# Nine-phase attention, expert and low-rank network over sixteen 128-row tiles

A Trainium2 kernel in raw Bass, and a series of changes to it. Each change is traced through the code, then its result is given.

The kernel keeps sixteen 128-row tiles in `x_res` and works on them in four groups of four, `with eng.Fori(0, G) as g`, once per phase. Phase 0 runs a tail; each later phase runs a body (one-head attention, many-head attention, experts or a low-rank layer) and, for phases below 9, a tail. In the tail the vector engine normalizes a group into `xnG` with the help of a power from the Pool engine, the tensor engine transposes it into `bank[7]`, and the scalar engine copies it into `xnT` for the next phase. `xnG` and `bank[7]` are single buffers reused by every group. Counted semaphores order the engines: `xn_ready`, `xnt_psum` and `xnT_ready` pass the tail along, and a `Chain` orders the vector engine's own dependent instructions.

## The inputs

The reference program's inputs, by name, type and shape:

~~~text
x: float32 [16, 128, 128]
ctx_1024: float32 [16, 77, 128]
mask_BxSxS2_ik0: int32 [16, 128, 77]
mask_BxS2_bk0: bool [16, 77]
L0_xattn_W: float32 [128, 128]
L0_xattn_b: float32 [128]
L0_ffn_Wg: float32 [128, 8]
L0_ffn_bg: float32 [8]
L0_ffn_W1: float32 [8, 128, 128]
L0_ffn_b1: float32 [8, 128]
L0_ffn_W2: float32 [8, 128, 128]
L0_ffn_b2: float32 [8, 128]
L1_xattn_Wq: float32 [1024, 128]
L1_xattn_bq: float32 [1024]
L1_xattn_Wk: float32 [1024, 128]
L1_xattn_bk: float32 [1024]
L1_xattn_Wv: float32 [1024, 128]
L1_xattn_bv: float32 [1024]
L1_xattn_Wo: float32 [128, 1024]
L1_ffn_Wr: float32 [8, 128]
L1_ffn_br: float32 [8]
L1_ffn_W1: float32 [8, 512, 128]
L1_ffn_b1: float32 [8, 512]
L1_ffn_W2: float32 [8, 128, 512]
L1_ffn_b2: float32 [8, 128]
L1_ffn_ln_w: float32 [128]
L1_ffn_ln_b: float32 [128]
L2_xattn_Wq: float32 [128, 128]
L2_xattn_bq: float32 [128]
L2_xattn_Wk: float32 [128, 128]
L2_xattn_bk: float32 [128]
L2_xattn_Wv: float32 [128, 128]
L2_xattn_bv: float32 [128]
L2_ffn_U1: float32 [128, 32]
L2_ffn_V1: float32 [32, 512]
L2_ffn_b1: float32 [512]
L2_ffn_U2: float32 [512, 32]
L2_ffn_V2: float32 [32, 128]
L2_ffn_b2: float32 [128]
L3_xattn_kv_gate: float32 []
L3_xattn_gamma_media: float32 [128]
L3_xattn_beta_media: float32 [128]
L3_xattn_gamma_lat: float32 [128]
L3_xattn_beta_lat: float32 [128]
L3_xattn_Wq: float32 [128, 512]
L3_xattn_Wk: float32 [128, 512]
L3_xattn_Wv: float32 [128, 512]
L3_xattn_Wout: float32 [512, 128]
L3_ffn_ln1_g: float32 [128]
L3_ffn_ln1_b: float32 [128]
L3_ffn_ln2_g: float32 [128]
L3_ffn_ln2_b: float32 [128]
L3_ffn_wq: float32 [128, 128]
L3_ffn_bq: float32 [128]
L3_ffn_wk: float32 [128, 128]
L3_ffn_bk: float32 [128]
L3_ffn_wv: float32 [128, 128]
L3_ffn_bv: float32 [128]
L3_ffn_wo: float32 [128, 128]
L3_ffn_bo: float32 [128]
L3_ffn_gate_w: float32 [128, 8]
L3_ffn_gate_b: float32 [8]
L3_ffn_w1: float32 [8, 128, 512]
L3_ffn_b1: float32 [8, 512]
L3_ffn_w2: float32 [8, 512, 128]
L3_ffn_b2: float32 [8, 128]
~~~

## The kernel

This version passes the check below. Parts that the changes do not touch are left out, as marked.

~~~python
from contextlib import ExitStack
import numpy as np
import concourse.bass as bass
from concourse import mybir
F32 = mybir.dt.float32
I32 = mybir.dt.int32
U8 = mybir.dt.uint8
ALU = mybir.AluOpType
ACT = mybir.ActivationFunctionType
AX = mybir.AxisListType
P = 128
T = 16
J = 4
G = T // J
GT = J * P
KC = 77
E = 8
F = 512
FC = F // P
H1, D1 = 16, 64
C1 = H1 * D1 // P
H3, D3 = 8, 64
C3 = H3 * D3 // P
K3 = KC + P
HS, DS = 16, 8
RANK = 32
EPS = 1e-5
EPS_POST = 1e-12
NEG0 = -1000000.0
NEG3 = -1e30
STOP = 9
W_SMALL = [("ident", P), ("headmask", HS), ("l0_w", P), ("l0_b", 1), ("f0_wg", E), ("f0_bg", 1), ("f0_b1", E),
           ("f0_b2", P), ("l1_bq", C1), ("l1_bk", C1), ("f1_wr", E), ("f1_br", 1), ("f1_b1", E * FC), ("f1_b2", P),
           ("l2_wq", P), ("l2_bq", 1), ("l2_wk", P), ("l2_bk", 1), ("l2_wv", P),
           ("f2_u1", RANK), ("f2_v1", F), ("f2_b1", FC), ("f2_u2", FC * RANK), ("f2_v2", P),
           ("l3_gm", 1), ("l3_bm", 1), ("l3_gl", 1), ("l3_bl", 1), ("l3_gate", 1),
           ("s_g1", 1), ("s_b1", 1), ("s_g2", 1), ("s_b2", 1), ("s_wq", P), ("s_bq", 1), ("s_wk", P), ("s_bk", 1),
           ("s_wv", P), ("s_wo", P), ("f3_wg", E), ("f3_bg", 1), ("f3_b1", E * FC), ("f3_b2", P)]
W_ROWS = [("l1_bv", H1 * D1), ("f1_lnw", P), ("f1_lnb", P), ("l2_bv", P), ("f2_b2", P), ("s_bv", P), ("s_bo", P)]
def columns(table):
    at, out = 0, {}
    for name, width in table:
        out[name] = (at, at + width)
        at += width
    return out, at
SMALL, N_SMALL = columns(W_SMALL)
ROWS, N_ROWS = columns(W_ROWS)
class Chain:
    def __init__(self, eng, sem):
        self.eng, self.sem, self.n = eng, sem, 0
    def link(self, ins):
        ins.then_inc(self.sem, 1)
        self.n += 1
    def after(self):
        self.eng.wait_ge(self.sem, self.n)
    def restart(self):
        self.after()
        self.eng.sem_clear(self.sem)
        self.n = 0
def build(nc, x_d, ctx_d, ctxT_d, mask0_d, mask3_d, small_d, rows_d, f0_d, l1_d, f1_d, l3_d, f3_d, out_d):
    with ExitStack() as ctx:
        def sb(name, shape, dt=F32):
            return ctx.enter_context(nc.sbuf_tensor(name, shape, dt))
        def sem(name):
            return ctx.enter_context(nc.semaphore(name))
# ... lines 66 to 105 left out
        psum = ctx.enter_context(nc.psum_tensor("psum", [P, 8 * 512], F32))
        bank = [psum[:, i * 512:(i + 1) * 512] for i in range(8)]
        def W(name, rows_=P):
            a, b = SMALL[name]
            return small[0:rows_, a:b]
        def R(name):
            a, b = ROWS[name]
            return rows[:, a:b]
# ... lines 114 to 119 left out
        out_done = sem("out_done")
        consts_ready = sem("consts_ready")
        dve_order = sem("dve_order")
        pool_order = sem("pool_order")
        var_ready, rstd_ready = sem("var_ready"), sem("rstd_ready")
        xn_ready, xnt_psum, xnT_ready = sem("xn_ready"), sem("xnt_psum"), sem("xnT_ready")
        x_final = sem("x_final")
        madd_ready = sem("madd_ready")
        LN_PER = [1, 1, 1, 1, 2, 1, 2, 2, 1]
        LN_BASE = [G * sum(LN_PER[:i]) for i in range(len(LN_PER) + 1)]
        def toks(t, n=P):
            return bass.ds(t * n, n)
        def grp(t):
            return t.rearrange("p (j d) -> p j d", j=J)
        block = ctx.enter_context(nc.Block())
        def ln_dve(dve, ch, src, dst, eps, n, used=None):
            for j in range(J):
                ch.link(dve.bn_stats(st[:, j, :], src[:, j, :]))
            ch.after()
            for j in range(J):
                ch.link(dve.bn_aggr(mv[:, j, :], st[:, j, :]))
            ch.after()
            dve.tensor_scalar(ve[:, :], mv[:, :, 1], eps, None, ALU.add).then_inc(var_ready, 1)
            dve.wait_ge(rstd_ready, n + 1)
            if used is not None:
                dve.wait_ge(xnt_psum, used)
            for j in range(J):
                ch.link(dve.tensor_scalar(dst[:, j, :], src[:, j, :], mv[:, j, 0:1], rstd[:, j:j + 1],
                                          ALU.subtract, ALU.mult))
            ch.after()
        def ln_pool(pool, n):
            pool.wait_ge(var_ready, n + 1)
            pool.tensor_tensor(rstd[:, :], ve[:, :], mhalf[:, :], ALU.pow).then_inc(rstd_ready, 1)
        def tail_dve(dve, ch, p, g):
            x_g = grp(x_res[:, toks(g, GT)])
            xl_g = grp(xl_res[:, toks(g, GT)])
            n = LN_BASE[p] + g * LN_PER[p]
            used = G * p + g + 1
            if p in (6, 7):
                ln_dve(dve, ch, x_g, xl_g, EPS, n)
                ln_dve(dve, ch, xl_g, grp(xnG[:, :]), EPS, n + 1, used)
            elif p == 8:
                ln_dve(dve, ch, xl_g, grp(xnG[:, :]), EPS, n, used)
            else:
                ln_dve(dve, ch, x_g, grp(xnG[:, :]), EPS, n + LN_PER[p] - 1, used)
            if p == 3:
                ch.link(dve.tensor_copy(xl_res[:, toks(g, GT)], xnG[:, :]))
                ch.after()
            dve.sem_inc(xn_ready, 1)
        def tail_pool(pool, p, g):
            for i in range(LN_PER[p]):
                ln_pool(pool, LN_BASE[p] + g * LN_PER[p] + i)
        def tail_pe(pe, p, g):
            pe.wait_ge(xn_ready, G * p + g + 1)
            pe.wait_ge(xnT_ready, G * p + g + 1)
            for j in range(J):
                ins = pe.transpose(bank[7][:, j * P:(j + 1) * P], xnG[:, j * P:(j + 1) * P], ident)
            ins.then_inc(xnt_psum, 1)
        def tail_act(act, p, g):
            act.wait_ge(xnt_psum, G * p + g + 2)
            gain = {6: "l3_gl", 7: "s_g1", 8: "s_g2"}.get(p)
            if gain:
                shift = {6: "l3_bl", 7: "s_b1", 8: "s_b2"}[p]
                ins = act.activation(xnT[:, toks(g, GT)], bank[7][:, :], ACT.Identity, bias=W(shift), scale=W(gain))
            else:
                ins = act.copy(xnT[:, toks(g, GT)], bank[7][:, :])
            ins.then_inc(xnT_ready, 1)
        def enter_phase(eng, p):
            eng.wait_ge(xnT_ready, G * (p + 1) + 1)
        class OneHead:
            def __init__(s, tag, p):
                s.tag, s.p = tag, p
                s.q_psum, s.q_ready = sem(f"{tag}_q_psum"), sem(f"{tag}_q_ready")
                s.k_psum, s.k_ready = sem(f"{tag}_k_psum"), sem(f"{tag}_k_ready")
                s.v_psum, s.v_ready = sem(f"{tag}_v_psum"), sem(f"{tag}_v_ready")
                s.s_psum, s.shift_ready, s.exp_ready = sem(f"{tag}_s_psum"), sem(f"{tag}_shift_ready"), sem(f"{tag}_exp_ready")
                s.pt_psum, s.pt_ready, s.o_psum = sem(f"{tag}_pt_psum"), sem(f"{tag}_pt_ready"), sem(f"{tag}_o_psum")
                s.ct_ready = sem(f"{tag}_ct_ready")
        A0 = OneHead("l0", 0)
        A2 = OneHead("l2", 4)
        qT1 = big[:, 0:GT]
        def vrow(t, n):
            return ctx_sb[:, bass.ds(t * (P + 1), n)]
        def onehead_pe(pe, A, g):
            first = A is A0
            rhs = xnT[:, toks(g, GT)]
            pe.matmul(bank[0][:, :], W("l0_w") if first else W("l2_wq"), rhs, start=True, stop=True).then_inc(A.q_psum, 1)
            if not first:
                pe.wait_ge(A.ct_ready, g + 1)
                pe.matmul(bank[2][:, 0:J * KC], W("l2_wk"), ctxTg[:, :], start=True, stop=True).then_inc(A.k_psum, 1)
                for j in range(J):
                    ins = pe.matmul(bank[3][0:KC, j * P:(j + 1) * P], ctxTg[:, j * KC:(j + 1) * KC], W("l2_wv"),
                                    start=True, stop=True)
                ins.then_inc(A.v_psum, 1)
                pe.wait_ge(A.k_ready, g + 1)
            pe.wait_ge(A.q_ready, g + 1)
            for j in range(J):
                keys = ctxT_sb[:, bass.ds((g * J + j) * KC, KC)] if first else kT[:, j * KC:(j + 1) * KC]
                ins = pe.matmul(bank[1][:, j * KC:(j + 1) * KC], qT1[:, j * P:(j + 1) * P], keys, start=True, stop=True)
            ins.then_inc(A.s_psum, 1)
            pe.wait_ge(A.exp_ready, g + 1)
            for j in range(J):
                ins = pe.transpose(bank[4][0:KC, j * P:(j + 1) * P], ebuf[:, j * KC:(j + 1) * KC], ident)
            ins.then_inc(A.pt_psum, 1)
            pe.wait_ge(A.pt_ready, g + 1)
            if not first:
                pe.wait_ge(A.v_ready, g + 1)
            for j in range(J):
                vals = ctx_sb[0:KC, bass.ds((g * J + j) * (P + 1), P + 1)] if first else kv[0:KC, j * (P + 1):(j + 1) * (P + 1)]
                ins = pe.matmul(bank[5 + j // 2][:, (j % 2) * 256:(j % 2) * 256 + P + 1], pT[0:KC, j * P:(j + 1) * P], vals,
                                start=True, stop=True)
            ins.then_inc(A.o_psum, 1)
        def onehead_act(act, A, g):
            first = A is A0
            act.wait_ge(A.q_psum, g + 1)
            act.activation(qT1, bank[0][:, :], ACT.Identity, bias=W("l0_b") if first else W("l2_bq")).then_inc(A.q_ready, 1)
            if not first:
                act.wait_ge(A.k_psum, g + 1)
                act.activation(kT[:, 0:J * KC], bank[2][:, 0:J * KC], ACT.Identity, bias=W("l2_bk")).then_inc(A.k_ready, 1)
            act.wait_ge(A.shift_ready, g + 1)
            act.activation(ebuf[:, 0:J * KC], madd[:, :] if first else tmp[:, 0:J * KC], ACT.Exp,
                           scale=1.0 if first else float(P) ** -0.5).then_inc(A.exp_ready, 1)
            act.wait_ge(A.pt_psum, g + 1)
            act.copy(pT[0:KC, 0:GT], bank[4][0:KC, :]).then_inc(A.pt_ready, 1)
        def onehead_dve(dve, ch, A, g):
            first = A is A0
            if not first:
                dve.wait_ge(A.v_psum, g + 1)
                vals = kv[0:KC, 0:J * (P + 1)].rearrange("p (j d) -> p j d", j=J)
                ch.link(dve.memset(vals[:, :, P:P + 1], 1.0))
                dve.tensor_tensor(vals[:, :, 0:P], grp(bank[3][0:KC, :]),
                                  R("l2_bv")[0:KC, None, :].to_broadcast((KC, J, P)), ALU.add).then_inc(A.v_ready, 1)
            dve.wait_ge(A.s_psum, g + 1)
            s_ps = bank[1][:, 0:J * KC]
            if first:
# ... lines 255 to 264 left out
            dst = (madd[:, :] if first else tmp[:, 0:J * KC]).rearrange("p (j k) -> p j k", j=J)
            dve.tensor_tensor(dst, src, mx[:, 0:J, None].to_broadcast((P, J, KC)), ALU.subtract).then_inc(A.shift_ready, 1)
            dve.wait_ge(A.o_psum, g + 1)
            for i in range(2):
                o = bank[5 + i][:, :].rearrange("p (j d) -> p j d", j=2)
# ... lines 270 to 276 left out
        def onehead_pool(pool, A, g):
            if A is A2:
                pool.wait_ge(ct_used, g + 1)
                pool.tensor_copy(ctxTg[:, :], ctxT_sb[:, bass.ds(g * J * KC, J * KC)]).then_inc(A.ct_ready, 1)
        gl_psum, gl_ready, g_psum, cw_ready = sem("gl_psum"), sem("gl_ready"), sem("g_psum"), sem("cw_ready")
        gap_ready, gexp_ready = sem("gap_ready"), sem("gexp_ready")
        h_psum, hT_ready, y_psum, y_used = sem("h_psum"), sem("hT_ready"), sem("y_psum"), sem("y_used")
        cwg_ready, cwt_psum, cwT_ready = sem("cwg_ready"), sem("cwt_psum"), sem("cwT_ready")
        H_BANKS, Y_BANKS = 4, 2
        class Experts:
            def __init__(s, k, p, fc, func, w, wg, bg, b1, b2, top):
                s.k, s.p, s.fc, s.func, s.w, s.wg, s.bg, s.b1, s.b2, s.top = k, p, fc, func, w, wg, bg, b1, b2, top
            def w1(s, e, c):
                return s.w[:, (e * s.fc + c) * P:(e * s.fc + c + 1) * P]
            def w2(s, e, c):
                at = E * s.fc + e * s.fc + c
                return s.w[:, at * P:(at + 1) * P]
# ... lines 294 to 296 left out
        HT_BASE = {0: H_BANKS, 1: H_BANKS + G * E, 2: H_BANKS + G * E + G * E * FC}
        YJ = E + 1
        def route_pe(pe, M):
            for g in range(G):
                pe.matmul(bank[4 + g][0:E, :], W(M.wg), xnT[:, g * GT:(g + 1) * GT], start=True, stop=True).then_inc(gl_psum, 1)
            pe.wait_ge(gl_ready, G * (M.k + 1))
            for t in range(T):
                ins = pe.transpose(bank[4][:, t * E:(t + 1) * E], gT_sb[:, t * P:(t + 1) * P], ident[0:E, 0:E])
            ins.then_inc(g_psum, 1)
        def route_act(act, M):
            for g in range(G):
                act.wait_ge(gl_psum, G * M.k + g + 1)
                act.activation(gT_sb[:, g * GT:(g + 1) * GT], bank[4 + g][0:E, :], ACT.Identity,
                               bias=W(M.bg, E)).then_inc(gl_ready, 1)
        def route_dve(dve, ch, M):
            def te(t):
                return t[:, :].rearrange("p (t e) -> p t e", t=T)
            def wide(v):
                return v[:, :, None].to_broadcast((P, T, E))
            def first_of_greatest(src, hot, top, scratch, at):
                ch.link(dve.tensor_reduce(top[:, :], te(src), AX.X, ALU.max))
                ch.after()
                ch.link(dve.tensor_tensor(te(scratch), te(src), wide(top), ALU.is_ge))
                ch.after()
                ch.link(dve.tensor_tensor(te(scratch), te(scratch), te(rank8), ALU.mult))
                ch.after()
                ch.link(dve.tensor_reduce(at[:, :], te(scratch), AX.X, ALU.max))
                ch.after()
                ch.link(dve.tensor_tensor(te(hot), te(scratch), wide(at), ALU.is_equal))
                ch.after()
# ... lines 327 to 331 left out
            else:
# ... lines 333 to 347 left out
                ch.after()
                ch.link(dve.tensor_tensor(cw[:, :], rt[2][:, :], rt[3][:, :], ALU.add))
                ch.after()
            ch.restart()
        def route_pool(pool):
            pool.wait_ge(gap_ready, 1)
            pool.tensor_tensor(rv[3][:, :], euler[:, :], rv[2][:, :], ALU.pow).then_inc(gexp_ready, 1)
        def experts_pe(pe, M, g):
            rhs = xnT[:, toks(g, GT)]
            n = E * M.fc
            def hidden(e):
                for c in range(M.fc):
                    k = e * M.fc + c
                    pe.wait_ge(hT_ready, HT_BASE[M.k] + g * n + k - H_BANKS + 1)
                    pe.matmul(bank[k % H_BANKS][:, :], M.w1(e, c), rhs, start=True, stop=True).then_inc(h_psum, 1)
            def y_job(i):
                pe.wait_ge(y_used, Y_BANKS + G * YJ * M.k + g * YJ + (i - 1 if i else 0))
                return bank[5 + i % 2]
            def biases():
                y = y_job(0)
                pe.wait_ge(cwT_ready, G * M.k + g + 1)
                for j in range(J):
                    ins = pe.matmul(y[:, j * P:(j + 1) * P], cwT[:, j * P:(j + 1) * P], W(M.b2, E), start=True, stop=True)
                ins.then_inc(y_psum, 1)
            def out(e):
                y = y_job(e + 1)
                pe.wait_ge(hT_ready, HT_BASE[M.k] + g * n + (e + 1) * M.fc)
                for j in range(J):
                    for c in range(M.fc):
                        at = ((e % 2) * M.fc + c) * GT + j * P
                        ins = pe.matmul(y[:, j * P:(j + 1) * P], big[:, at:at + P], M.w2(e, c),
                                        start=(c == 0), stop=(c == M.fc - 1))
                ins.then_inc(y_psum, 1)
            hidden(0)
            pe.wait_ge(cwg_ready, G * M.k + g + 1)
            if M is not M3:
                pe.wait_ge(xnT_ready, G * (M.p + 1) + g + 1)
            for j in range(J):
                ins = pe.transpose(bank[7][0:E, j * P:(j + 1) * P], cwg[:, j * E:(j + 1) * E], ident)
            ins.then_inc(cwt_psum, 1)
            hidden(1)
            biases()
            for e in range(E):
                out(e)
                if e + 2 < E:
                    hidden(e + 2)
        def experts_act(act, M, g):
            n = E * M.fc
            def hidden(e):
                for c in range(M.fc):
                    k = e * M.fc + c
                    act.wait_ge(h_psum, HT_BASE[M.k] - H_BANKS + g * n + k + 1)
                    if c == 0:
                        act.wait_ge(y_psum, Y_BANKS + G * YJ * M.k + g * YJ + (e if e >= 2 else e - 1))
                    at = ((e % 2) * M.fc + c) * GT
                    act.activation(big[:, at:at + GT], bank[k % H_BANKS][:, :], M.func,
                                   bias=W(M.b1)[:, k:k + 1]).then_inc(hT_ready, 1)
            hidden(0)
            act.wait_ge(cwt_psum, G * M.k + g + 2)
            act.copy(cwT[:, :], bank[7][0:E, :]).then_inc(cwT_ready, 1)
            for e in range(1, E):
                hidden(e)
        def experts_dve(dve, ch, M, g):
            dve.wait_ge(cwt_psum, G * M.k + g + 1)
# ... lines 412 to 446 left out
        NJ = 2 * J
        class Heads:
            def __init__(s, k, p, nh, d, nk, scale, wo):
                s.k, s.p, s.nh, s.d, s.nk, s.scale, s.wo = k, p, nh, d, nk, scale, wo
                s.jh = nh // 2
                s.sl = s.jh // 2
                s.ob = 2 if s.jh * (d + 1) > 512 else 1
                s.oc = nh * d // P
        HL1 = Heads(0, 2, H1, D1, KC, D1 ** -0.5, lambda c: w16_sb[:, 3072 + c * P:3072 + (c + 1) * P])
        HL3 = Heads(1, 6, H3, D3, K3, D3 ** -0.5, lambda c: w16_sb[:, 1536 + c * P:1536 + (c + 1) * P])
        HLS = Heads(2, 7, HS, DS, P, DS ** -0.5, lambda c: W("s_wo"))
        def banked(A, ap, width):
            return ap.rearrange("p (b r) -> p b r", b=2)[:, :, 0:A.sl * width].rearrange("p b (s k) -> p b s k", s=A.sl)
        def e_slot(A, i):
            return ebuf[:, (i % 2) * 1024:(i % 2) * 1024 + A.jh * A.nk]
        def e_head(A, i, u):
            at = (i % 2) * 1024 + ((u % 2) * A.sl + u // 2) * A.nk
            return ebuf[:, at:at + A.nk]
        def o_cols(A, u):
            w = A.d + 1
            if A.ob == 2:
                return bank[6 + u % 2][:, (u // 2) * w:(u // 2) * w + w]
            at = ((u % 2) * A.sl + u // 2) * w
            return bank[6][:, at:at + w]
        def heads_pe(pe, A, g):
            nb = NJ * (G * A.k + g)
            tb = J * (G * A.k + g)
            def scores(i):
# ... lines 475 to 477 left out
                for u in range(A.jh):
# ... lines 479 to 489 left out
                    ins = pe.matmul(out, lhsT, rhs, start=True, stop=True)
                ins.then_inc(s_psum, 1)
            def turn(i):
                pe.wait_ge(exp_ready, nb + i + 1)
                if i >= 4 and i % 2 == 0:
                    pe.wait_ge(w_used, tb + (i - 4) // 2 + 1)
                if i:
                    pe.wait_ge(pt_ready, nb + i)
                for u in range(A.jh):
                    e = e_head(A, i, u)
                    if A is HL3:
                        pe.transpose(bank[4][0:KC, u * P:(u + 1) * P], e[:, 0:KC], ident)
                        ins = pe.transpose(bank[5][:, u * P:(u + 1) * P], e[:, KC:K3], ident)
                    else:
                        ins = pe.transpose(bank[4 + u // 4][0:A.nk, (u % 4) * P:(u % 4 + 1) * P], e, ident)
                ins.then_inc(pt_psum, 1)
            def weigh(i):
                j, hh = i // 2, i % 2
                pe.wait_ge(pt_ready, nb + i + 1)
                if i:
                    pe.wait_ge(o_ready, nb + i)
                for u in range(A.jh):
                    h = hh * A.jh + u
                    w = A.d + 1
                    slot = (i % 2) * 1024
                    if A is HL3:
                        at = (j * H3 + h) * w
                        pe.matmul(o_cols(A, u), pT[0:KC, slot + u * P:slot + (u + 1) * P], kv[0:KC, at:at + w],
                                  start=True, stop=False)
                        at += J * H3 * w
                        ins = pe.matmul(o_cols(A, u), pT[:, slot + 512 + u * P:slot + 512 + (u + 1) * P], kv[:, at:at + w],
                                        start=False, stop=True)
                    else:
                        at = (j * A.nh + h) * w
                        ins = pe.matmul(o_cols(A, u), pT[0:A.nk, slot + u * P:slot + (u + 1) * P], kv[0:A.nk, at:at + w],
                                        start=True, stop=True)
                ins.then_inc(o_psum, 1)
            def turn_out(t):
                pe.wait_ge(o_ready, nb + 2 * t + 2)
                for c in range(A.oc):
                    ins = pe.transpose(bank[6 + c // 4][:, (c % 4) * P:(c % 4 + 1) * P], ob[:, c * P:(c + 1) * P], ident)
                ins.then_inc(ot_psum, 1)
            def project(t):
                pe.wait_ge(ot_ready, tb + t + 1)
                pe.wait_ge(pt_ready, nb + min(2 * t + 4, NJ))
                for c in range(A.oc):
                    ins = pe.matmul(bank[4][:, 0:P], oT[:, c * P:(c + 1) * P], A.wo(c), start=(c == 0), stop=(c == A.oc - 1))
                ins.then_inc(w_psum, 1)
            scores(0)
            scores(1)
            for i in range(NJ + 2):
                if i < NJ:
                    turn(i)
                if 1 <= i <= NJ:
                    if i >= 3 and i % 2 == 1:
                        pe.wait_ge(ot_ready, tb + (i - 3) // 2 + 1)
                    weigh(i - 1)
                if i + 2 < NJ:
                    scores(i + 2)
                if i % 2 == 0 and i >= 2:
                    turn_out((i - 2) // 2)
                if i % 2 == 1 and i >= 3:
                    project((i - 3) // 2)
            pe.wait_ge(w_used, tb + J)
        def heads_act(act, A, g):
            nb = NJ * (G * A.k + g)
            tb = J * (G * A.k + g)
            def exps(i):
                act.wait_ge(shift_ready, nb + i + 1)
                act.activation(e_slot(A, i), e_slot(A, i), ACT.Exp, scale=A.scale).then_inc(exp_ready, 1)
            def turned(i):
                slot = (i % 2) * 1024
                act.wait_ge(pt_psum, nb + i + 1)
                if i >= 2:
                    act.wait_ge(o_psum, nb + i - 1)
                if A is HL3:
                    act.copy(pT[0:KC, slot:slot + 512], bank[4][0:KC, :])
                    act.copy(pT[:, slot + 512:slot + 1024], bank[5][:, :]).then_inc(pt_ready, 1)
                else:
                    act.copy(pT[0:A.nk, slot:slot + A.jh * P], psum[0:A.nk, 4 * 512:4 * 512 + A.jh * P]).then_inc(pt_ready, 1)
            exps(0)
            exps(1)
            for i in range(NJ + 1):
                if i < NJ:
                    turned(i)
                if i + 2 < NJ:
                    exps(i + 2)
                if i % 2 == 0 and i >= 2:
                    t = (i - 2) // 2
                    act.wait_ge(ot_psum, tb + t + 1)
                    if t:
                        act.wait_ge(w_psum, tb + t)
                    act.copy(oT[:, 0:A.oc * P], psum[:, 6 * 512:6 * 512 + A.oc * P]).then_inc(ot_ready, 1)
        def heads_dve(dve, ch, A, g):
            nb = NJ * (G * A.k + g)
            tb = J * (G * A.k + g)
            def shift(i):
                dve.wait_ge(s_psum, nb + i + 1)
                if i >= 2:
                    dve.wait_ge(pt_psum, nb + i - 1)
                b = 2 * (i % 2) * 512
                s = banked(A, psum[:, b:b + 1024], A.nk)
                if A is HL3:
                    m = mask3_f[:, bass.ds((g * J + i // 2) * KC, KC)]
                    ch.link(dve.tensor_tensor(s[:, :, :, 0:KC], s[:, :, :, 0:KC],
                                              m[:, None, None, :].to_broadcast((P, 2, A.sl, KC)), ALU.add))
                    ch.after()
                top = mx[:, (i % 2) * 8:(i % 2) * 8 + A.jh].rearrange("p (b s) -> p b s", b=2)
                ch.link(dve.tensor_reduce(top, s, AX.X, ALU.max))
                ch.after()
                dst = e_slot(A, i).rearrange("p (b s k) -> p b s k", b=2, s=A.sl)
                dve.tensor_tensor(dst, s, top[:, :, :, None].to_broadcast((P, 2, A.sl, A.nk)),
                                  ALU.subtract).then_inc(shift_ready, 1)
            def norm(i):
                dve.wait_ge(o_psum, nb + i + 1)
                if i % 2 == 0 and i >= 2:
                    dve.wait_ge(ot_psum, tb + i // 2)
                w = A.d + 1
                if A.ob == 2:
                    o = psum[:, 6 * 512:8 * 512].rearrange("p (b r) -> p b r", b=2)[:, :, 0:A.sl * w]
                    o = o.rearrange("p b (s d) -> p b s d", s=A.sl)
                else:
                    o = bank[6][:, 0:A.jh * w].rearrange("p (b s d) -> p b s d", b=2, s=A.sl)
                r = rs[:, 0:A.jh].rearrange("p (b s) -> p b s", b=2)
                ch.link(dve.reciprocal(r[:, :, :, None], o[:, :, :, A.d:w]))
                ch.after()
                at = (i % 2) * A.jh * A.d
                dst = ob[:, at:at + A.jh * A.d].rearrange("p (s b d) -> p b s d", b=2, s=A.sl)
                dve.tensor_tensor(dst, o[:, :, :, 0:A.d], r[:, :, :, None].to_broadcast((P, 2, A.sl, A.d)),
                                  ALU.mult).then_inc(o_ready, 1)
            def add_x(t):
                dve.wait_ge(w_psum, tb + t + 1)
                res = xl_res if A is HLS else x_res
                x_t = res[:, toks(g * J + t)]
                dve.tensor_tensor(x_t, bank[4][:, 0:P], x_t, ALU.add).then_inc(w_used, 1)
            shift(0)
            shift(1)
            for i in range(NJ + 2):
# ... lines 628 to 631 left out
                if i % 2 == 1 and i >= 3:
                    add_x((i - 3) // 2)
            dve.wait_ge(w_used, tb + J)
            if A is HLS:
                xl_g = grp(xl_res[:, toks(g, GT)])
# ... lines 637 to 641 left out
        NV = 2 * J
        def l1_front_pe(pe, g):
            pe.wait_ge(l1_ct_ready, g + 1)
            for c in range(C1):
# ... lines 646 to 651 left out
                i = c
                pe.wait_ge(l1_v_ready, g * NV + i + 1)
                pe.matmul(bank[4 + i % 2][0:KC, :], ctxTg[:, (i // 2) * KC:(i // 2 + 1) * KC],
                          w16_sb[:, 2048 + (i % 2) * 512:2048 + (i % 2 + 1) * 512],
                          start=True, stop=True).then_inc(l1_v_psum, 1)
            pe.wait_ge(l1_q_ready, (g + 1) * C1 + 2)
            pe.wait_ge(l1_k_ready, (g + 1) * C1 + 2)
            pe.wait_ge(l1_v_ready, (g + 1) * NV + 2)
        def l1_front_act(act, g):
            for c in range(C1):
                act.wait_ge(l1_q_psum, g * C1 + c + 1)
                act.activation(big[:, c * GT:(c + 1) * GT], bank[c % 2][:, :], ACT.Identity,
                               bias=W("l1_bq")[:, c:c + 1]).then_inc(l1_q_ready, 1)
                act.wait_ge(l1_k_psum, g * C1 + c + 1)
                act.activation(kT[:, c * J * KC:(c + 1) * J * KC], bank[2 + c % 2][:, 0:J * KC], ACT.Identity,
                               bias=W("l1_bk")[:, c:c + 1]).then_inc(l1_k_ready, 1)
        def l1_front_dve(dve, ch, g):
            v = kv[0:KC, :].rearrange("p (j h d) -> p j h d", j=J, h=H1)
            dve.wait_ge(l1_v_psum, g * NV + 1)
            for j in range(J):
                ch.link(dve.memset(v[:, j, :, D1:D1 + 1], 1.0))
            ch.after()
            for i in range(NV):
                dve.wait_ge(l1_v_psum, g * NV + i + 1)
                a = (i % 2) * 8
                dve.tensor_tensor(v[:, i // 2, a:a + 8, 0:D1], bank[4 + i % 2][0:KC, :].rearrange("p (h d) -> p h d", h=8),
                                  R("l1_bv")[0:KC, a * D1:(a + 8) * D1].rearrange("p (h d) -> p h d", h=8),
                                  ALU.add).then_inc(l1_v_ready, 1)
        def l1_front_pool(pool, g):
            pool.wait_ge(ctl1_used, g + 1)
            pool.tensor_copy(ctxTg[:, :], ctxT_sb[:, bass.ds(g * J * KC, J * KC)]).then_inc(l1_ct_ready, 1)
        ctl1_used = sem("ctl1_used")
        lr_p_psum, lr_p_ready, lr_h_psum, lr_h_ready = sem("lr_p_psum"), sem("lr_p_ready"), sem("lr_h_psum"), sem("lr_h_ready")
        lr_q_psum, lr_q_ready, lr_o_psum = sem("lr_q_psum"), sem("lr_q_ready"), sem("lr_o_psum")
        def lowrank_pe(pe, g):
            pe.matmul(bank[0][0:RANK, :], W("f2_u1"), xnT[:, toks(g, GT)], start=True, stop=True).then_inc(lr_p_psum, 1)
            pe.wait_ge(lr_p_ready, g + 1)
            for c in range(FC):
                pe.matmul(bank[1 + c][:, :], W("f2_v1", RANK)[:, c * P:(c + 1) * P], kT[0:RANK, 0:GT],
                          start=True, stop=True).then_inc(lr_h_psum, 1)
            for c in range(FC):
                pe.wait_ge(lr_h_ready, g * FC + c + 1)
                ins = pe.matmul(bank[5][0:RANK, :], W("f2_u2")[:, c * RANK:(c + 1) * RANK], big[:, c * GT:(c + 1) * GT],
                                start=(c == 0), stop=(c == FC - 1))
            ins.then_inc(lr_q_psum, 1)
# ... lines 697 to 701 left out
        def lowrank_act(act, g):
            act.wait_ge(lr_p_psum, g + 1)
            act.copy(kT[0:RANK, 0:GT], bank[0][0:RANK, :]).then_inc(lr_p_ready, 1)
            for c in range(FC):
                act.wait_ge(lr_h_psum, g * FC + c + 1)
                act.activation(big[:, c * GT:(c + 1) * GT], bank[1 + c][:, :], ACT.Gelu_apprx_tanh,
                               bias=W("f2_b1")[:, c:c + 1]).then_inc(lr_h_ready, 1)
            act.wait_ge(lr_q_psum, g + 1)
            act.copy(kT[0:RANK, GT:2 * GT], bank[5][0:RANK, :]).then_inc(lr_q_ready, 1)
        def lowrank_dve(dve, ch, g):
            x_g = x_res[:, toks(g, GT)]
            dve.wait_ge(lr_o_psum, g + 1)
            ch.link(dve.tensor_tensor(x_g, bank[6][:, :], x_g, ALU.add))
            ch.after()
            ch.link(dve.tensor_tensor(grp(x_g), grp(x_g), R("f2_b2")[:, None, :].to_broadcast((P, J, P)), ALU.add))
            ch.after()
# ... lines 718 to 722 left out
        def l3_front_dve(dve, ch, g):
            dve.wait_ge(xnT_ready, G * 7 + 1)
            dve.wait_ge(s_psum, NJ * (G + g))
            dve.wait_ge(xnt_psum, G * 7 + 1 + g)
            dve.tensor_scalar(latG, xnT[:, toks(g, GT)], W("l3_gate"), None, ALU.mult).then_inc(l3_lg_ready, 1)
            src = ctx_sb[:, bass.ds(g * J * (P + 1), J * (P + 1))].rearrange("p (j d) -> p j d", j=J)
            for j in range(J):
# ... lines 730 to 733 left out
            ch.after()
            dve.tensor_scalar(ve[:, :], mv[:, :, 1], EPS, None, ALU.add).then_inc(cvar_ready, 1)
            dve.wait_ge(crstd_ready, g + 1)
            for j in range(J):
# ... lines 738 to 756 left out
        def l3_front_pool(pool, g):
            pool.wait_ge(cvar_ready, g + 1)
            pool.tensor_tensor(rstd[:, :], ve[:, :], mhalf[:, :], ALU.pow).then_inc(crstd_ready, 1)
# ... lines 760 to 788 left out
        def l3_front_act(act, g):
            for c in range(C3):
                act.wait_ge(l3_q_psum, g * C3 + c + 1)
                act.copy(big[:, c * GT:(c + 1) * GT], bank[c][:, :]).then_inc(l3_q_ready, 1)
            act.wait_ge(l3_cn_psum, g + 1)
            act.activation(ctxTg[:, :], bank[4][:, 0:J * KC], ACT.Identity, bias=W("l3_bm"), scale=W("l3_gm")).then_inc(l3_ct_ready, 1)
            for c in range(C3):
                dst = kT[:, c * J * K3:(c + 1) * J * K3].rearrange("p (j k) -> p j k", j=J)
                for half, (a, n) in enumerate(((0, KC), (KC, P))):
                    act.wait_ge(l3_k_psum, g * NK3 + 2 * c + half + 1)
                    act.copy(dst[:, :, a:a + n],
                             bank[(2 * c + half) % 4][:, 0:J * n].rearrange("p (j k) -> p j k", j=J)).then_inc(l3_k_ready, 1)
# ... lines 801 to 803 left out
        def ls_front_pool(pool, g):
            pool.wait_ge(xnT_ready, G * 8 + 1)
            pool.wait_ge(s_psum, NJ * (2 * G + g))
            pool.tensor_copy(kT[:, 2 * GT:3 * GT], xnT[:, toks(g, GT)]).then_inc(ls_h_ready, 1)
            pool.wait_ge(ls_k_ready, g + 1)
            for j in range(J):
                if j >= 2:
                    pool.wait_ge(s_psum, NJ * (2 * G + g) + 2 * (j - 1))
                dst = big[:, (j % 2) * 2048:(j % 2 + 1) * 2048].rearrange("p (h k) -> p h k", h=HS)
                pool.tensor_tensor(dst, kT[:, None, j * P:(j + 1) * P].to_broadcast((P, HS, P)),
                                   W("headmask")[:, :, None].to_broadcast((P, HS, P)), ALU.mult).then_inc(kx_ready, 1)
        def ls_front_pe(pe, g):
            rhs = xnT[:, toks(g, GT)]
            pe.matmul(bank[0][:, :], W("s_wk"), rhs, start=True, stop=True).then_inc(ls_k_psum, 1)
            pe.matmul(bank[1][:, :], W("s_wq"), rhs, start=True, stop=True).then_inc(ls_q_psum, 1)
            pe.wait_ge(ls_h_ready, g + 1)
            for j in range(J):
                ins = pe.matmul(bank[2][:, j * P:(j + 1) * P], kT[:, 2 * GT + j * P:2 * GT + (j + 1) * P], W("s_wv"),
                                start=True, stop=True)
            ins.then_inc(ls_v_psum, 1)
            pe.wait_ge(ls_q_ready, g + 1)
            pe.wait_ge(ls_v_ready, g + 1)
        def ls_front_act(act, g):
            act.wait_ge(ls_k_psum, g + 1)
            act.activation(kT[:, 0:GT], bank[0][:, :], ACT.Identity, bias=W("s_bk")).then_inc(ls_k_ready, 1)
            act.wait_ge(ls_q_psum, g + 1)
            act.activation(kT[:, GT:2 * GT], bank[1][:, :], ACT.Identity, bias=W("s_bq")).then_inc(ls_q_ready, 1)
        def ls_front_dve(dve, ch, g):
            dve.wait_ge(ls_v_psum, g + 1)
            w = DS + 1
            v = kv[:, 0:J * HS * w].rearrange("p (j h d) -> p (j h) d", j=J, h=HS)
            ch.link(dve.memset(v[:, :, DS:w], 1.0))
            ch.after()
            for j in range(J):
                vj = kv[:, j * HS * w:(j + 1) * HS * w].rearrange("p (h d) -> p h d", h=HS)
                ch.link(dve.tensor_tensor(vj[:, :, 0:DS], bank[2][:, j * P:(j + 1) * P].rearrange("p (h d) -> p h d", h=HS),
                                          R("s_bv").rearrange("p (h d) -> p h d", h=HS), ALU.add))
            ch.after()
            dve.sem_inc(ls_v_ready, 1)
        def groups(eng, body):
            with eng.Fori(0, G) as g:
                body(g)
        def by_tile(t):
            return t.rearrange("p (t d) -> p t d", t=T)
        @block.sync
        def _(sp):
# ... lines 850 to 855 left out
            sp.dma_start(by_tile(ctx_sb[:, :])[:, :, 0:P], ctx_d.rearrange("t k d -> k t d")).then_inc(in_ctx, 16)
            sp.dma_start(rows[:, :], rows_d.to_broadcast((P, N_ROWS))).then_inc(in_rows, 16)
            sp.dma_start(mask3_sb[:, :], mask3_d.to_broadcast((P, T * KC))).then_inc(in_mask3, 16)
            sp.dma_start(f0_sb[:, :], f0_d).then_inc(in_f0, 16)
            sp.dma_start(w16_sb[:, :], l1_d).then_inc(in_w16, 16)
# ... lines 861 to 870 left out
        def run(eng, n, body):
            if STOP >= n:
                groups(eng, body)
        @block.gpsimd
        def _(pool):
# ... lines 876 to 882 left out
            pool.wait_ge(in_masks, 16)
            pool.tensor_scalar(unmask_f, mask0_sb[:, :], -1.0, 1.0, ALU.mult, ALU.add).then_inc(madd_ready, 1)
            pool.wait_ge(in_mask3, 16)
            pool.tensor_scalar(mask3_f[:, :], mask3_sb[:, :], NEG3, None, ALU.mult).then_inc(madd_ready, 1)
            groups(pool, lambda g: tail_pool(pool, 0, g))
            def copy_l1(g):
                l1_front_pool(pool, g)
                tail_pool(pool, 3, g)
            def copy_l2(g):
                onehead_pool(pool, A2, g)
                tail_pool(pool, 5, g)
            def l3(g):
                l3_front_pool(pool, g)
                tail_pool(pool, 7, g)
            def ls(g):
                ls_front_pool(pool, g)
                tail_pool(pool, 8, g)
# ... lines 900 to 910 left out
        def _(dve):
# ... lines 912 to 918 left out
            ch.restart()
            dve.wait_ge(madd_ready, 2)
            dve.wait_ge(in_rows, 16)
            def phase(p, body):
                def whole(g):
                    body(g)
                    if p < 9:
                        tail_dve(dve, ch, p, g)
                    ch.restart()
                run(dve, p, whole)
            def last(g):
                experts_dve(dve, ch, M3, g)
                dve.sem_inc(x_final, 1)
# ... lines 932 to 956 left out
            def phase(p, body):
                def whole(g):
                    body(g)
                    if p < 9:
                        tail_act(act, p, g)
                run(act, p, whole)
# ... lines 963 to 978 left out
        def _(pe):
# ... lines 980 to 986 left out
            def phase(p, body):
                def whole(g):
                    body(g)
                    if p < 9:
                        tail_pe(pe, p, g)
                run(pe, p, whole)
# ... lines 993 to 1004 left out
            def l1(g):
                l1_front_pe(pe, g)
                pe.sem_inc(ctl1_used, 1)
                heads_pe(pe, HL1, g)
# ... lines 1009 to 1014 left out
            if STOP >= 5:
                enter_phase(pe, 4)
            def l2(g):
                onehead_pe(pe, A2, g)
                pe.sem_inc(ct_used, 1)
# ... lines 1020 to 1035 left out
def kernel(**inputs):
# ... lines 1037 to 1039 left out
    def pad(m):
        m = m.reshape(m.shape[0], -1)
        return np.concatenate([m, np.zeros((P - m.shape[0], m.shape[1]), m.dtype)], 0)
    def chunks(v):
        return v.reshape(-1, P).T
# ... lines 1045 to 1070 left out
    def inner(m):
        return m.transpose(1, 0, 2).reshape(P, -1)
# ... lines 1073 to 1087 left out
    for name, arr in arrays.items():
        arr = np.ascontiguousarray(arr)
        feeds[f"in_{name}"] = arr
        args.append(nc.dram_tensor(f"in_{name}", arr.shape, mybir.dt.from_np(arr.dtype), kind="ExternalInput").ap())
    args.append(nc.dram_tensor("out_x", (T, P, P), F32, kind="ExternalOutput").ap())
# ... lines 1093 to 1096 left out
~~~

## The check

Each version is built for the chip and then run in the instruction-level simulator with its race detector on. The run must end, and the outputs must be finite and agree with the reference within bounds. A version can fail by a data race (a PSUM bank conflict among them), a semaphore race, a deadlock, NaN or inf, wrong values, a read of memory that it has not written, or a refusal by the build. The simulator fills memory that was never written with NaN and refuses most reads of bytes that still belong to an earlier tile.

## Change 1, to the kernel above

~~~diff
--- before.py
+++ after.py
@@ -141,8 +141,6 @@
             ch.after()
             dve.tensor_scalar(ve[:, :], mv[:, :, 1], eps, None, ALU.add).then_inc(var_ready, 1)
             dve.wait_ge(rstd_ready, n + 1)
-            if used is not None:
-                dve.wait_ge(xnt_psum, used)
             for j in range(J):
                 ch.link(dve.tensor_scalar(dst[:, j, :], src[:, j, :], mv[:, j, 0:1], rstd[:, j:j + 1],
                                           ALU.subtract, ALU.mult))
@@ -154,14 +152,14 @@
             x_g = grp(x_res[:, toks(g, GT)])
             xl_g = grp(xl_res[:, toks(g, GT)])
             n = LN_BASE[p] + g * LN_PER[p]
-            used = G * p + g + 1
+            dve.wait_ge(xnt_psum, G * p + g + 1)
             if p in (6, 7):
                 ln_dve(dve, ch, x_g, xl_g, EPS, n)
-                ln_dve(dve, ch, xl_g, grp(xnG[:, :]), EPS, n + 1, used)
+                ln_dve(dve, ch, xl_g, grp(xnG[:, :]), EPS, n + 1)
             elif p == 8:
-                ln_dve(dve, ch, xl_g, grp(xnG[:, :]), EPS, n, used)
+                ln_dve(dve, ch, xl_g, grp(xnG[:, :]), EPS, n)
             else:
-                ln_dve(dve, ch, x_g, grp(xnG[:, :]), EPS, n + LN_PER[p] - 1, used)
+                ln_dve(dve, ch, x_g, grp(xnG[:, :]), EPS, n + LN_PER[p] - 1)
             if p == 3:
                 ch.link(dve.tensor_copy(xl_res[:, toks(g, GT)], xnG[:, :]))
                 ch.after()
~~~

The change takes the wait on `xnt_psum` out of `ln_dve`, where it stood before the normalized write, and puts it, with the same count, ahead of the layer norms in `tail_dve`. Two things are to be checked: whether `xnt_psum` can reach that count without anything the vector engine does later in the same tail, and whether every write of `xnG` still follows the transposes that read its previous contents.

`tail_pe` increments `xnt_psum` once per tail, on the last of four transposes. The kernel above already asks for G*p + g + 1 ahead of `dve.sem_inc(xn_ready, 1)`, which those transposes await, so for p = g = 0 the count 1 stands without any tail. Later, the last increment needed is the preceding tail's. Its transposes wait for that tail's `xn_ready`, already sent, and for `xnT_ready` at G*p + g, which still earlier tails supply on top of a first count that, like that of `xnt_psum`, stands without any tail. The work now behind the wait, `bn_stats`, `bn_aggr`, the `var_ready` increment for `ln_pool` and, at p 6 and 7, the first norm's write of `xl_g`, is nothing that those transposes await. The count is reached.

In the printed lines `xnG` is written by the four `tensor_scalar` of an `ln_dve` call whose `dst` is `grp(xnG[:, :])`. Every such call follows the new wait on the same vector queue. The Trainium skill's TensorE page states that matmuls complete in program order, so the increment on the last transpose covers all four reads. The other reader, the copy at `p == 3`, is closed by `ch.after()` before the next tail. Each write follows the reads of the old contents.

Verdict: it passes the check.

Result: the version passed the check.

## Change 2, to the kernel above

This one passes the check and is taken as given; later changes start from it.

~~~diff
--- before.py
+++ after.py
@@ -187,16 +187,15 @@
         def enter_phase(eng, p):
             eng.wait_ge(xnT_ready, G * (p + 1) + 1)
         class OneHead:
-            def __init__(s, tag, p):
+            def __init__(s, tag, p, base):
                 s.tag, s.p = tag, p
-                s.q_psum, s.q_ready = sem(f"{tag}_q_psum"), sem(f"{tag}_q_ready")
-                s.k_psum, s.k_ready = sem(f"{tag}_k_psum"), sem(f"{tag}_k_ready")
-                s.v_psum, s.v_ready = sem(f"{tag}_v_psum"), sem(f"{tag}_v_ready")
-                s.s_psum, s.shift_ready, s.exp_ready = sem(f"{tag}_s_psum"), sem(f"{tag}_shift_ready"), sem(f"{tag}_exp_ready")
-                s.pt_psum, s.pt_ready, s.o_psum = sem(f"{tag}_pt_psum"), sem(f"{tag}_pt_ready"), sem(f"{tag}_o_psum")
-                s.ct_ready = sem(f"{tag}_ct_ready")
-        A0 = OneHead("l0", 0)
-        A2 = OneHead("l2", 4)
+                for k in ("q_psum", "q_ready", "k_psum", "k_ready", "v_psum", "v_ready", "ct_ready", "s_psum", "madd_ready",
+                          "shift_ready", "exp_ready", "pt_psum", "pt_ready", "o_psum"):
+                    setattr_(s, k, sem(f"{tag}_{k}"))
+        def setattr_(o, k, v):
+            o.__dict__[k] = v
+        A0 = OneHead("l0", 0, 0)
+        A2 = OneHead("l2", 4, 0)
         qT1 = big[:, 0:GT]
         def vrow(t, n):
             return ctx_sb[:, bass.ds(t * (P + 1), n)]
~~~

## Change 3, on top of change 2

~~~diff
--- before.py
+++ after.py
@@ -154,29 +154,24 @@
             x_g = grp(x_res[:, toks(g, GT)])
             xl_g = grp(xl_res[:, toks(g, GT)])
             n = LN_BASE[p] + g * LN_PER[p]
-            used = G * p + g + 1
             if p in (6, 7):
                 ln_dve(dve, ch, x_g, xl_g, EPS, n)
-                ln_dve(dve, ch, xl_g, grp(xnG[:, :]), EPS, n + 1, used)
+                ln_dve(dve, ch, xl_g, grp(xnG[:, :]), EPS, n + 1)
             elif p == 8:
-                ln_dve(dve, ch, xl_g, grp(xnG[:, :]), EPS, n, used)
+                ln_dve(dve, ch, xl_g, grp(xnG[:, :]), EPS, n)
             else:
-                ln_dve(dve, ch, x_g, grp(xnG[:, :]), EPS, n + LN_PER[p] - 1, used)
-            if p == 3:
-                ch.link(dve.tensor_copy(xl_res[:, toks(g, GT)], xnG[:, :]))
-                ch.after()
+                ln_dve(dve, ch, x_g, grp(xnG[:, :]), EPS, n + LN_PER[p] - 1)
             dve.sem_inc(xn_ready, 1)
         def tail_pool(pool, p, g):
             for i in range(LN_PER[p]):
                 ln_pool(pool, LN_BASE[p] + g * LN_PER[p] + i)
         def tail_pe(pe, p, g):
             pe.wait_ge(xn_ready, G * p + g + 1)
-            pe.wait_ge(xnT_ready, G * p + g + 1)
             for j in range(J):
                 ins = pe.transpose(bank[7][:, j * P:(j + 1) * P], xnG[:, j * P:(j + 1) * P], ident)
             ins.then_inc(xnt_psum, 1)
         def tail_act(act, p, g):
-            act.wait_ge(xnt_psum, G * p + g + 2)
+            act.wait_ge(xnt_psum, G * p + g + 1)
             gain = {6: "l3_gl", 7: "s_g1", 8: "s_g2"}.get(p)
             if gain:
                 shift = {6: "l3_bl", 7: "s_b1", 8: "s_b2"}[p]
@@ -507,6 +502,8 @@
                 pe.wait_ge(pt_ready, nb + i + 1)
                 if i:
                     pe.wait_ge(o_ready, nb + i)
+                if i >= 2 and i % 2 == 0:
+                    pe.wait_ge(ot_ready, tb + i // 2 - 1 + (0 if i > 0 else 0)) if i >= 4 else None
                 for u in range(A.jh):
                     h = hh * A.jh + u
                     w = A.d + 1
@@ -540,6 +537,8 @@
                 if i < NJ:
                     turn(i)
                 if 1 <= i <= NJ:
+                    if i - 1 >= 2 and (i - 1) % 2 == 1 - 1:
+                        pass
                     if i >= 3 and i % 2 == 1:
                         pe.wait_ge(ot_ready, tb + (i - 3) // 2 + 1)
                     weigh(i - 1)
@@ -590,8 +589,9 @@
                 s = banked(A, psum[:, b:b + 1024], A.nk)
                 if A is HL3:
                     m = mask3_f[:, bass.ds((g * J + i // 2) * KC, KC)]
-                    ch.link(dve.tensor_tensor(s[:, :, :, 0:KC], s[:, :, :, 0:KC],
-                                              m[:, None, None, :].to_broadcast((P, 2, A.sl, KC)), ALU.add))
+                    ins = dve.tensor_tensor(s[:, :, :, 0:KC], s[:, :, :, 0:KC],
+                                            m[:, None, None, :].to_broadcast((P, 2, A.sl, KC)), ALU.add)
+                    ch.link(ins)
                     ch.after()
                 top = mx[:, (i % 2) * 8:(i % 2) * 8 + A.jh].rearrange("p (b s) -> p b s", b=2)
                 ch.link(dve.tensor_reduce(top, s, AX.X, ALU.max))
@@ -677,6 +677,7 @@
                                   R("l1_bv")[0:KC, a * D1:(a + 8) * D1].rearrange("p (h d) -> p h d", h=8),
                                   ALU.add).then_inc(l1_v_ready, 1)
         def l1_front_pool(pool, g):
+            pool.wait_ge(l1_v_psum, g * NV + 0) if False else None
             pool.wait_ge(ctl1_used, g + 1)
             pool.tensor_copy(ctxTg[:, :], ctxT_sb[:, bass.ds(g * J * KC, J * KC)]).then_inc(l1_ct_ready, 1)
         ctl1_used = sem("ctl1_used")
~~~

The change removes the `xnt_psum` wait's argument, the `xl_res` copy and the `xnT_ready` wait from the tails, lowers the count in `tail_act` by one, and edits `weigh`. Two things are to be checked: whether `tail_act` reads `bank[7]` only after the transposes that fill it for that group, and whether every reader of `xl_res` finds the values it needs.

In the version it starts from, `tail_dve` at p = g = 0 waits for `xnt_psum` at 1 before `dve.sem_inc(xn_ready, 1)`, and `tail_pe` transposes only once `xn_ready` is 1. The count 1 therefore stands before any tail's transposes. `tail_act` now asks for G*p + g + 1, which is that same 1. The scalar engine reads all of `bank[7][:, :]` while the vector engine is still normalizing. The other printed writers of `bank[7]`, in `route_pe`, `experts_pe` and `heads_pe`, belong to phases fed by `xnT`, which this tail produces. The bank is read unwritten.

For `xl_res`, the tails at p 6 and 7 write `xl_g` before reading it, and `add_x` for `HLS` follows them, so these readers do not need the deleted copy.

Further faults remain, among them these two: `used` no longer reaches `ln_dve`, so `xnG` can be overwritten early, and `tail_pe` no longer waits for the bank to be copied out. Both need a first transpose to be pending, whereas the scalar read is open before one.

Verdict: it reads memory that it has not written, or goes out of bounds.

Result: the version read memory that it had not written, or went out of bounds.

~~~text
RuntimeError: Attempt to read data for psum tensor psum (id: 1) accessed memory that's uninitialized
~~~

## Change 4, on top of change 2

~~~diff
--- before.py
+++ after.py
@@ -141,8 +141,6 @@
             ch.after()
             dve.tensor_scalar(ve[:, :], mv[:, :, 1], eps, None, ALU.add).then_inc(var_ready, 1)
             dve.wait_ge(rstd_ready, n + 1)
-            if used is not None:
-                dve.wait_ge(xnt_psum, used)
             for j in range(J):
                 ch.link(dve.tensor_scalar(dst[:, j, :], src[:, j, :], mv[:, j, 0:1], rstd[:, j:j + 1],
                                           ALU.subtract, ALU.mult))
@@ -507,6 +505,8 @@
                 pe.wait_ge(pt_ready, nb + i + 1)
                 if i:
                     pe.wait_ge(o_ready, nb + i)
+                if i >= 2 and i % 2 == 0:
+                    pe.wait_ge(ot_ready, tb + i // 2 - 1 + (0 if i > 0 else 0)) if i >= 4 else None
                 for u in range(A.jh):
                     h = hh * A.jh + u
                     w = A.d + 1
@@ -540,6 +540,8 @@
                 if i < NJ:
                     turn(i)
                 if 1 <= i <= NJ:
+                    if i - 1 >= 2 and (i - 1) % 2 == 1 - 1:
+                        pass
                     if i >= 3 and i % 2 == 1:
                         pe.wait_ge(ot_ready, tb + (i - 3) // 2 + 1)
                     weigh(i - 1)
@@ -590,8 +592,9 @@
                 s = banked(A, psum[:, b:b + 1024], A.nk)
                 if A is HL3:
                     m = mask3_f[:, bass.ds((g * J + i // 2) * KC, KC)]
-                    ch.link(dve.tensor_tensor(s[:, :, :, 0:KC], s[:, :, :, 0:KC],
-                                              m[:, None, None, :].to_broadcast((P, 2, A.sl, KC)), ALU.add))
+                    ins = dve.tensor_tensor(s[:, :, :, 0:KC], s[:, :, :, 0:KC],
+                                            m[:, None, None, :].to_broadcast((P, 2, A.sl, KC)), ALU.add)
+                    ch.link(ins)
                     ch.after()
                 top = mx[:, (i % 2) * 8:(i % 2) * 8 + A.jh].rearrange("p (b s) -> p b s", b=2)
                 ch.link(dve.tensor_reduce(top, s, AX.X, ALU.max))
@@ -677,6 +680,7 @@
                                   R("l1_bv")[0:KC, a * D1:(a + 8) * D1].rearrange("p (h d) -> p h d", h=8),
                                   ALU.add).then_inc(l1_v_ready, 1)
         def l1_front_pool(pool, g):
+            pool.wait_ge(l1_v_psum, g * NV + 0) if False else None
             pool.wait_ge(ctl1_used, g + 1)
             pool.tensor_copy(ctxTg[:, :], ctxT_sb[:, bass.ds(g * J * KC, J * KC)]).then_inc(l1_ct_ready, 1)
         ctl1_used = sem("ctl1_used")
~~~

The change removes the wait on `xnt_psum` from `ln_dve`, leaving `used` without effect, adds an `ot_ready` wait in `weigh`, and restates the mask addition in `shift`. Two things are to be checked: whether the `ot_ready` count awaited in `weigh` is reachable from work already issued, and whether each write of `xnG` is ordered after the previous group's transposes have read it.

In `weigh`, the new wait acts at i = 4 and 6, for `ot_ready` at tb + 1 and tb + 2. These calls come in trips 5 and 7 of the loop in `heads_pe`, right after `pe.wait_ge(ot_ready, tb + (i - 3) // 2 + 1)`, which asks for tb + 2 and tb + 3 there. The `turn_out` calls behind those counts were issued in trips 2, 4 and 6. The added wait is already met when it is reached.

`xnG` is one buffer for all groups. After group 0 the vector engine sends `dve.sem_inc(xn_ready, 1)`, and the tensor engine may start its four transposes of `xnG`. In the tail of group 1 in phase 0, the vector engine waits on its own chain and on `rstd_ready` at 2, which `ln_pool` gives from `var_ready` alone. Neither depends on the tensor engine. The first `tensor_scalar` then writes `dst[:, 0, :]`, the slice that group 0's first transpose reads, with nothing ordering the two. That transpose can take group 1's rows for group 0.

Verdict: it fails with a data race.

Result: the version failed with a data race.

~~~text
RaceCondition: Single-core race (core 0)
WRITE(xnG) without proper synchronization with prior op READ(xnG) which is PE instruction #1, but this WRITE is only synchronized with PE instructions through #0.
Prior Instruction I-2860 :  PE Matmult wait:S[xnT_ready]>=R[PE_tmp_2856] out=[dt.float32@psum_set+3584:[[4096, 128], [1, 128]]] in=[dt.float32@small_set:[[2485, 128], [1, 128]], dt.float32@xnG_set:[[512, 128], [1, 128]]] start_tensor_calc=True stop_tensor_calc=True is_transpose=True tile_size=(128, 128) tile_position=(0, 0) 
[cut]
~~~
